# Fixed instruction order on four engines, with the expert prefetch re-placed, in a fused attention and mixture-of-experts kernel

A Trainium2 kernel in Tile, reviewed for correctness before it was run.

## The reference

~~~python
import numpy as np
import jax
import jax.numpy as jnp
def _softmax(x, axis=-1):
    return jax.nn.softmax(x, axis=axis)
def _gelu(x):
    return jax.nn.gelu(x, approximate=True)
def _silu(x):
    return jax.nn.silu(x)
def _sigmoid(x):
    return jax.nn.sigmoid(x)
def _layernorm(x, axis=-1, eps=1e-05):
    m = jnp.mean(x, axis=axis, keepdims=True)
    v = jnp.var(x, axis=axis, keepdims=True)
    return (x - m) / jnp.sqrt(v + eps)
def _scatter_add(tgt, idx, src, axis=0):
    return tgt.at[idx].add(src)
def _segment_sum(src, seg, n):
    return jax.ops.segment_sum(src, seg, n)
kernel_name = 'mk_prb_d1_jaxref_r8_d39e0a'
def setup_inputs(seed: int=0):
    np.random.seed(seed)
    _w = jnp.asarray
    def _L0_attn_setup():
        import jax, jax.numpy as jnp
        import numpy as np
        NUM_BUCKETS = 63
        def _rp_bucket(N):
            rel = jnp.arange(N)[None, :] - jnp.arange(N)[:, None]
            half = NUM_BUCKETS // 2
            return (jnp.clip(rel, -half, half) + half).astype(jnp.int32)
        key = jax.random.key(seed)
        ks = jax.random.split(key, 7)
        B, N, C, H = (4, 128, 128, 16)
        hd = C // H
        g = lambda k, shp, sc: jax.random.normal(k, shp, jnp.float32) * sc
        return {'x': g(ks[0], (B, N, C), 1.0), 'w_qkv': g(ks[1], (3 * C, C), C ** (-0.5)), 'w_proj': g(ks[2], (C, C), C ** (-0.5)), 'b_proj': jnp.zeros((C,), jnp.float32), 'rpe_q_table': g(ks[3], (H, hd, NUM_BUCKETS), 0.02), 'rpe_k_table': g(ks[4], (H, hd, NUM_BUCKETS), 0.02), 'rpe_v_table': g(ks[5], (H, NUM_BUCKETS, hd), 0.02)}
    _L0_attn_in = _L0_attn_setup()
    def _L0_ffn_setup():
        import jax, jax.numpy as jnp
        import numpy as np
        E = 64
        K = 6
        CAP = 64
        ROUTE_SCALE = 1.0
        key = jax.random.key(seed)
        ks = jax.random.split(key, 9)
        B, S, D, I = (2, 128, 128, 88)
        SI = 2 * I
        s = 0.02
        return {'x': jax.random.normal(ks[0], (B, S, D), jnp.float32), 'gate_w': jax.random.normal(ks[1], (E, D), jnp.float32) * s, 'gate_b': jnp.zeros((E,), jnp.float32), 'w1': jax.random.normal(ks[2], (E, I, D), jnp.float32) * s, 'w2': jax.random.normal(ks[3], (E, D, I), jnp.float32) * s, 'w3': jax.random.normal(ks[4], (E, I, D), jnp.float32) * s, 'ws1': jax.random.normal(ks[5], (SI, D), jnp.float32) * s, 'ws2': jax.random.normal(ks[6], (D, SI), jnp.float32) * s, 'ws3': jax.random.normal(ks[7], (SI, D), jnp.float32) * s}
    _L0_ffn_in = _L0_ffn_setup()
    _d = {'L0_attn_x': _L0_attn_in['x'], 'L0_attn_w_qkv': _L0_attn_in['w_qkv'], 'L0_attn_w_proj': _L0_attn_in['w_proj'], 'L0_attn_b_proj': _L0_attn_in['b_proj'], 'L0_attn_rpe_q_table': _L0_attn_in['rpe_q_table'], 'L0_attn_rpe_k_table': _L0_attn_in['rpe_k_table'], 'L0_attn_rpe_v_table': _L0_attn_in['rpe_v_table'], 'L0_ffn_gate_w': _L0_ffn_in['gate_w'], 'L0_ffn_gate_b': _L0_ffn_in['gate_b'], 'L0_ffn_w1': _L0_ffn_in['w1'], 'L0_ffn_w2': _L0_ffn_in['w2'], 'L0_ffn_w3': _L0_ffn_in['w3'], 'L0_ffn_ws1': _L0_ffn_in['ws1'], 'L0_ffn_ws2': _L0_ffn_in['ws2'], 'L0_ffn_ws3': _L0_ffn_in['ws3']}
    _x0 = _d['L0_attn_x']
    _d['L0_attn_x'] = jax.random.normal(jax.random.fold_in(jax.random.key(seed), 1), (4, 1024, 128), dtype=_x0.dtype)
    del _x0
    return _d
def reference(L0_attn_x, L0_attn_w_qkv, L0_attn_w_proj, L0_attn_b_proj, L0_attn_rpe_q_table, L0_attn_rpe_k_table, L0_attn_rpe_v_table, L0_ffn_gate_w, L0_ffn_gate_b, L0_ffn_w1, L0_ffn_w2, L0_ffn_w3, L0_ffn_ws1, L0_ffn_ws2, L0_ffn_ws3):
    def _L0_attn_ref(x, w_qkv, w_proj, b_proj, rpe_q_table, rpe_k_table, rpe_v_table):
        import jax, jax.numpy as jnp
        import numpy as np
        NUM_BUCKETS = 63
        def _rp_bucket(N):
            rel = jnp.arange(N)[None, :] - jnp.arange(N)[:, None]
            half = NUM_BUCKETS // 2
            return (jnp.clip(rel, -half, half) + half).astype(jnp.int32)
        B, N, C = x.shape
        H = rpe_k_table.shape[0]
        hd = C // H
        scale = hd ** (-0.5)
        qkv = (x @ w_qkv.T).reshape(B, N, 3, H, hd).transpose(2, 0, 3, 1, 4)
        q, k, v = (qkv[0] * scale, qkv[1], qkv[2])
        attn = jnp.einsum('bhid,bhjd->bhij', q, k)
        rp = _rp_bucket(N)
        idx = rp[None, None]
        qL = jnp.einsum('bhid,hdm->bhim', q, rpe_k_table)
        attn = attn + jnp.take_along_axis(qL, idx, axis=-1)
        kL = jnp.einsum('bhjd,hdm->bhjm', k * scale, rpe_q_table)
        attn = attn + jnp.swapaxes(jnp.take_along_axis(kL, idx, axis=-1), 2, 3)
        attn = jax.nn.softmax(attn, axis=-1)
        out = jnp.einsum('bhij,bhjd->bhid', attn, v)
        a_t = attn.transpose(2, 3, 0, 1)
        S = jax.vmap(lambda a, seg: jax.ops.segment_sum(a, seg, num_segments=NUM_BUCKETS))(a_t, rp)
        out = out + jnp.einsum('inbh,hnd->bhid', S, rpe_v_table)
        x_out = out.transpose(0, 2, 1, 3).reshape(B, N, C)
        return x_out @ w_proj.T + b_proj
    def _L0_ffn_ref(x, gate_w, gate_b, w1, w2, w3, ws1, ws2, ws3):
        import jax, jax.numpy as jnp
        import numpy as np
        E = 64
        K = 6
        CAP = 64
        ROUTE_SCALE = 1.0
        shape = x.shape
        D = shape[-1]
        xf = x.reshape(-1, D)
        T = xf.shape[0]
        scores = jax.nn.softmax(xf @ gate_w.T, axis=-1)
        _, idx = jax.lax.top_k(scores + gate_b, K)
        weights = jnp.take_along_axis(scores, idx, axis=1) * ROUTE_SCALE
        flat_e = idx.reshape(-1)
        order = jnp.argsort(flat_e)
        se = flat_e[order]
        counts = jnp.bincount(flat_e, length=E)
        starts = jnp.cumsum(counts) - counts
        pos = jnp.arange(T * K) - starts[se]
        tok = order // K
        xb = jnp.zeros((E, CAP, D), xf.dtype).at[se, pos].set(xf[tok], mode='drop')
        h = jax.nn.silu(jnp.einsum('ecd,eid->eci', xb, w1)) * jnp.einsum('ecd,eid->eci', xb, w3)
        yb = jnp.einsum('eci,edi->ecd', h, w2)
        valid = (pos < CAP).astype(xf.dtype)
        contrib = yb[se, jnp.minimum(pos, CAP - 1)]
        wf = weights.reshape(-1)[order] * valid
        y = jnp.zeros_like(xf).at[tok].add(contrib * wf[:, None])
        z = jax.nn.silu(xf @ ws1.T) * (xf @ ws3.T) @ ws2.T
        return (y + z).reshape(shape)
    x = L0_attn_x
    xn = _layernorm(x, axis=-1)
    x = x + _L0_attn_ref(xn, L0_attn_w_qkv, L0_attn_w_proj, L0_attn_b_proj, L0_attn_rpe_q_table, L0_attn_rpe_k_table, L0_attn_rpe_v_table) + _L0_ffn_ref(xn, L0_ffn_gate_w, L0_ffn_gate_b, L0_ffn_w1, L0_ffn_w2, L0_ffn_w3, L0_ffn_ws1, L0_ffn_ws2, L0_ffn_ws3)
    return x
_drawn_inputs = setup_inputs
def setup_inputs(seed=0):
    import zlib
    import numpy as np
    out = dict(_drawn_inputs(seed))
    spreads = {'L0_attn_b_proj': (0.0, 0.367), 'L0_ffn_gate_b': (0.0, 0.8)}
    factors = {'L0_attn_rpe_q_table': 39.96,
     'L0_attn_rpe_k_table': 64.0,
     'L0_attn_rpe_v_table': 16.493,
     'L0_ffn_gate_w': 8.0,
     'L0_ffn_w1': 8.0,
     'L0_ffn_w2': 8.0,
     'L0_ffn_w3': 8.0,
     'L0_ffn_ws1': 8.0,
     'L0_ffn_ws2': 8.0,
     'L0_ffn_ws3': 8.0}
    for name, (base, spread) in spreads.items():
        noise = np.random.default_rng([zlib.crc32(name.encode()), seed]).standard_normal(out[name].shape)
        drawn = base * np.exp(spread * noise) if base else spread * noise
        out[name] = jnp.asarray(drawn.astype(out[name].dtype))
    for name, factor in factors.items():
        out[name] = (out[name] * factor).astype(out[name].dtype)
    return out
~~~

## The kernel before

This version passed the check below.

~~~python
from contextlib import ExitStack
import numpy as np
import concourse.bass as bass
import concourse.tile as tile
from concourse import mybir
from concourse._compat import with_exitstack
F32 = mybir.dt.float32
I32 = mybir.dt.int32
AF = mybir.ActivationFunctionType
ALU = mybir.AluOpType
AX = mybir.AxisListType
P = 128
B, N, C = 4, 1024, 128
T = B * N
H, HD = 16, 8
PAD = 32
NP = N + 2 * PAD
SCALE = HD ** -0.5
EXT = 191
NEG = -1.0e30
E, TOPK, CAP, FI, SI = 64, 6, 64, 88, 176
UNITS = 16
SLOTS = 32
@with_exitstack
def attention_moe_kernel(ctx: ExitStack, tc: tile.TileContext, ins: dict, out: bass.AP):
    nc = tc.nc
    pe, act, dve, pool = nc.tensor, nc.scalar, nc.vector, nc.gpsimd
    ctx.enter_context(tc.manual_schedule(engines={mybir.EngineType.PE}))
    def mm(o, lhsT, rhs, start, stop=True):
        pe.matmul(o, lhsT, rhs, start=start, stop=stop, skip_group_check=True)
    def flip(o, in_, start):
        pe.matmul(o, in_, ident, start=start, stop=True, is_transpose=True, skip_group_check=True)
    cp = ctx.enter_context(tc.tile_pool(name="const", bufs=1))
    wk = ctx.enter_context(tc.tile_pool(name="work", bufs=2))
    ps2 = ctx.enter_context(tc.tile_pool(name="ps2", bufs=2, space=bass.MemoryType.PSUM))
    ps1 = ctx.enter_context(tc.tile_pool(name="ps1", bufs=3, space=bass.MemoryType.PSUM))
    pacc = ctx.enter_context(tc.tile_pool(name="acc", bufs=1, space=bass.MemoryType.PSUM))
    def psum(name):
        return ps2.tile([P, 2, 512], F32, tag="ps2", name=name)
    def bank(name):
        return ps1.tile([P, 512], F32, tag="ps1", name=name)
    def load(name, eng, src=None, shape=None, p=None):
        src = ins[name] if src is None else src
        t = (p or cp).tile(list(src.shape) if shape is None else shape, F32, tag=name, name=name)
        eng.dma_start(t, src)
        return t
    xacc = cp.tile([P, T // P, C], F32, name="xacc")
    x_t = ins["x"].rearrange("(n p) c -> p n c", p=P)
    for b in range(B):
        (nc.sync if b % 2 == 0 else nc.scalar).dma_start(xacc[:, 8 * b : 8 * b + 8, :], x_t[:, 8 * b : 8 * b + 8, :])
    ident = load("ident", nc.scalar)
    eps = cp.tile([P, 1], F32, name="eps")
    dve.memset(eps, 1e-5)
    mask_q = load("mask_q", nc.scalar)
    mask_k = load("mask_k", nc.scalar)
    mask_s = load("mask_s", nc.scalar)
    s_sel = load("s_sel", nc.scalar)
    scl_u = load("scl_u", nc.scalar)
    pat_u = load("pat_u", nc.scalar)
    pat_l = load("pat_l", nc.scalar)
    pat_k = load("pat_k", nc.scalar)
    wv = load("w_v", nc.sync)
    wp = load("w_proj", nc.sync)
    rv_ul = cp.tile([P, 2, 4, 36], F32, name="rv_ul")
    nc.sync.dma_start(rv_ul.rearrange("p a g r -> p (a g r)"), ins["rv_ul"].partition_broadcast(P))
    b_proj = cp.tile([P, C], F32, name="b_proj")
    nc.sync.dma_start(b_proj, ins["b_proj"].partition_broadcast(P))
    wq = cp.tile([P, 512], F32, name="wq")
    wkk = cp.tile([P, 512], F32, name="wkk")
    wqr = cp.tile([P, 1024], F32, name="wqr")
    wkr = cp.tile([P, 512], F32, name="wkr")
    with tc.tile_pool(name="setup", bufs=1) as sp:
        bm = load("head_mask", nc.sync, p=sp)
        tabs = load("tab_ends", nc.sync, p=sp)
        diff = sp.tile([P, 1], F32, name="diff")
        dve.tensor_sub(diff, tabs[:, 0:1], tabs[:, 1:2])
        for name, w_sb, w_rep, cols in (
            ("q", wq, wqr, ((9, tabs[:, 1:2]), (11, diff))),
            ("k", wkk, wkr, ((10, tabs[:, 2:3]), (12, tabs[:, 3:4]))),
        ):
            w_nat = load("w_" + name, nc.sync, p=sp)
            sel = load("sel_" + name, nc.scalar, p=sp)
            selv = sel.rearrange("p (h r) -> p h r", r=32)
            for r, s in cols:
                dve.tensor_scalar(selv[:, :, r], bm, s, SCALE, ALU.mult, ALU.mult)
            pw = psum("p_w" + name)
            mm(pw[:, 0, :], w_nat, sel, True)
            dve.tensor_copy(w_sb, pw[:, 0, :])
            rep = load("rep_" + name, nc.scalar, p=sp)
            for c in range(rep.shape[1] // 512):
                pw = psum(f"p_r{name}{c}")
                mm(pw[:, 0, :], w_nat, rep[:, 512 * c : 512 * c + 512], True)
                act.copy(w_rep[:, 512 * c : 512 * c + 512], pw[:, 0, :])
    xs_d = nc.dram_tensor("xs_rows", (T + 1, C + E), F32).ap()
    y_d = nc.dram_tensor("y_rows", (T + CAP, C), F32).ap()
    m_d = nc.dram_tensor("m_rows", (2, 4, N), F32).ap()
    s_d = nc.dram_tensor("s_rows", (2, 4, N), F32).ap()
    r_d = nc.dram_tensor("r_rows", (2, 4, N), F32).ap()
    def rows_of(d, b):
        return d[N * b : N * b + N, :].rearrange("(n p) c -> p n c", p=P)
    xnT = cp.tile([P, B, NP], F32, name="xnT")
    pool.memset(xnT[:, :, 0:PAD], 0.0)
    pool.memset(xnT[:, :, PAD + N : NP], 0.0)
    def layer_norm(b):
        mv = wk.tile([P, 8, 2], F32, tag="mv", name=f"mv{b}")
        for t in range(8):
            st = wk.tile([P, 6], F32, tag="st", name=f"st{b}_{t}", bufs=4)
            dve.bn_stats(st, xacc[:, 8 * b + t, :])
            dve.bn_aggr(mv[:, t, :], st)
        rstd = wk.tile([P, 8], F32, tag="rstd", name=f"rstd{b}")
        act.activation(rstd, mv[:, :, 1], AF.Sqrt, bias=eps)
        dve.reciprocal(rstd, rstd)
        px = psum(f"pxT{b}")
        xr = wk.tile([P, 8, C], F32, tag="et", name=f"xr{b}", bufs=4)
        for t in range(8):
            xn = xr[:, t, :]
            dve.tensor_scalar(xn, xacc[:, 8 * b + t, :], mv[:, t, 0:1], rstd[:, t : t + 1], ALU.subtract, ALU.mult)
            flip(px[:, t // 4, 128 * (t % 4) : 128 * (t % 4) + 128], xn, t % 4 == 0)
        xv = xacc[:, 8 * b : 8 * b + 8, :]
        pool.tensor_tensor(xv, xv, b_proj.unsqueeze(1).to_broadcast([P, 8, C]), ALU.add)
        nc.sync.dma_start(rows_of(xs_d, b)[:, :, 0:C], xr)
        act.copy(xnT[:, b, PAD : PAD + N], px.rearrange("p c i -> p (c i)"))
    gather_i = cp.tile([CAP, E], I32, name="gather_i")
    scatter_i = cp.tile([CAP, E], I32, name="scatter_i")
    def zero_rows():
        zero = wk.tile([P, 8, C], F32, tag="o", name="zero", bufs=1)
        pool.memset(zero, 0.0)
        nc.sync.dma_start(xs_d[T : T + 1, :], zero.rearrange("p n c -> p (n c)")[0:1, 0 : C + E])
        for b in range(B):
            nc.sync.dma_start(rows_of(y_d, b), zero)
        nc.sync.dma_start(y_d[T : T + CAP, :], zero[0:CAP, 0, :])
    def route(b, rp, key, gw, gb, back, tok_val, slot_c):
        pg = bank(f"pg{b}")
        for t in range(8):
            mm(pg[:, E * t : E * t + E], xnT[:, b, PAD + 128 * t : PAD + 128 * t + 128], gw, t == 0)
        lg = pg.rearrange("p (t e) -> p t e", e=E)
        sc = rp.tile([P, 8, E], F32, tag="sc", name=f"sc{b}")
        red = rp.tile([P, 2, 8], F32, tag="red", name=f"red{b}", bufs=2)
        dve.reduce_max(red[:, 0], lg, axis=AX.X)
        dve.tensor_tensor(sc, lg, red[:, 0].unsqueeze(2).to_broadcast([P, 8, E]), ALU.subtract)
        act.activation(sc, sc, AF.Exp)
        yield
        dve.tensor_reduce(red[:, 1], sc, axis=AX.X, op=ALU.add)
        dve.reciprocal(red[:, 1], red[:, 1])
        dve.tensor_tensor(sc, sc, red[:, 1].unsqueeze(2).to_broadcast([P, 8, E]), ALU.mult)
        nc.sync.dma_start(rows_of(xs_d, b)[:, :, C : C + E], sc)
        bi = rp.tile([P, 8, E], F32, tag="bi", name=f"bi{b}")
        mr = rp.tile([P, 8, E], F32, tag="mr", name=f"mr{b}")
        dve.tensor_tensor(bi, sc, gb.unsqueeze(1).to_broadcast([P, 8, E]), ALU.add)
        for k in range(TOPK):
            yield
            dve.reduce_max(red[:, 0], bi, axis=AX.X)
            dve.tensor_tensor(mr, bi, red[:, 0].unsqueeze(2).to_broadcast([P, 8, E]), ALU.is_equal)
            dve.tensor_tensor(mr, mr, back.unsqueeze(1).to_broadcast([P, 8, E]), ALU.mult)
            dve.reduce_max(red[:, 1], mr, axis=AX.X)
            dve.tensor_tensor(mr, mr, red[:, 1].unsqueeze(2).to_broadcast([P, 8, E]), ALU.is_equal)
            dve.scalar_tensor_tensor(bi, mr, NEG, bi, ALU.mult, ALU.add)
        yield
        dve.tensor_scalar(mr, bi, NEG / 2, None, ALU.is_lt)
        dve.tensor_tensor(mr, mr, tok_val[:, 8 * b : 8 * b + 8].unsqueeze(2).to_broadcast([P, 8, E]), ALU.mult)
        kr = slice(E * (b // 2), E * (b // 2) + E)
        pk = psum(f"pkey{b}")
        for t in range(8):
            mm(pk[kr, t // 4, 128 * (t % 4) : 128 * (t % 4) + 128], mr[:, t, :], ident, t % 4 == 0)
        act.copy(key[kr, N * (b % 2) : N * (b % 2) + N], pk[kr].rearrange("p c i -> p (c i)"))
        yield
    def slots(rp, key, slot_c):
        part = rp.tile([P, CAP], F32, name="part")
        both = rp.tile([E, 2, CAP], F32, name="both")
        first = rp.tile([E, CAP], F32, name="first")
        for k in range(CAP // 8):
            dve.max(part[:, 8 * k : 8 * k + 8], key)
            dve.match_replace(key, part[:, 8 * k : 8 * k + 8], key, 0.0)
            yield
        for k in range(2):
            nc.sync.dma_start(both[:, k, :], part[E * k : E * k + E, :])
        yield
        flat = both.rearrange("e k c -> e (k c)")
        for k in range(CAP // 8):
            dve.max(first[:, 8 * k : 8 * k + 8], flat)
            dve.match_replace(flat, first[:, 8 * k : 8 * k + 8], flat, 0.0)
        pf = bank("pfirst")
        mm(pf[0:CAP, 0:E], first, ident[0:E, 0:E], True)
        tok = rp.tile([CAP, E], F32, name="tok")
        miss = rp.tile([CAP, E], F32, name="miss")
        dve.tensor_scalar(tok, pf[0:CAP, 0:E], -1.0, float(T), ALU.mult, ALU.add)
        dve.tensor_scalar(miss, pf[0:CAP, 0:E], 0.0, slot_c, ALU.is_equal, ALU.mult)
        dve.tensor_copy(gather_i, tok)
        dve.tensor_tensor(miss, miss, tok, ALU.add)
        dve.tensor_copy(scatter_i, miss)
        yield
    def routing_setup(rp):
        gw = load("gate_w", nc.sync, p=rp)
        gb = rp.tile([P, E], F32, name="gb")
        nc.sync.dma_start(gb, ins["gate_b"].partition_broadcast(P))
        back = rp.tile([P, E], F32, name="back")
        nc.sync.dma_start(back, ins["back"].partition_broadcast(P))
        tok_val = load("tok_val", nc.sync, p=rp)
        slot_c = load("slot_c", nc.sync, p=rp)
        key = rp.tile([P, T // 2], F32, name="key")
        return key, gw, gb, back, tok_val, slot_c
    ws1 = load("ws1", nc.sync)
    ws3 = load("ws3", nc.sync)
    ws2 = load("ws2", nc.sync)
    def silu_mul(o, h1, h3):
        act.activation(o, h1, AF.Tanh, scale=0.5)
        dve.scalar_tensor_tensor(o, o, 1.0, h1, ALU.add, ALU.mult)
        dve.scalar_tensor_tensor(o, o, 0.5, h3, ALU.mult, ALU.mult)
    def load_experts(mp, q):
        es = slice(4 * q, 4 * q + 4)
        w1 = mp.tile([C, 4, FI], F32, tag="w1", name=f"w1_{q}")
        w3 = mp.tile([C, 4, FI], F32, tag="w3", name=f"w3_{q}")
        w2 = mp.tile([FI, 4, C], F32, tag="w2", name=f"w2_{q}")
        nc.sync.dma_start(w1, ins["w1"][:, es, :])
        nc.sync.dma_start(w3, ins["w3"][:, es, :])
        nc.sync.dma_start(w2, ins["w2"][:, es, :])
        xg = mp.tile([CAP, 4, C + E], F32, tag="xg", name=f"xg{q}")
        for e in range(4):
            pool.indirect_dma_start(
                out=xg[:, e, :], out_offset=None, in_=xs_d[:, :],
                in_offset=bass.IndirectOffsetOnAxis(ap=gather_i[:, 4 * q + e : 4 * q + e + 1], axis=0),
            )
        return w1, w3, w2, xg
    def experts(mp, q, w1, w3, w2, xg):
        px = bank(f"pxg{q}")
        for e in range(4):
            mm(px[:, CAP * e : CAP * e + CAP], xg[:, e, 0:C], ident[0:CAP, 0:CAP], e == 0)
        xgT = mp.tile([C, 4 * CAP], F32, tag="xgT", name=f"xgT{q}", bufs=1)
        dve.tensor_copy(xgT, px[:, 0 : 4 * CAP])
        yield
        ph = bank(f"ph{q}").rearrange("p (k x) -> p k x", k=2)
        for k, w in ((0, w1), (1, w3)):
            for e in range(4):
                mm(ph[0:FI, k, CAP * e : CAP * e + CAP], w[:, e, :], xgT[:, CAP * e : CAP * e + CAP], e == 0 and k == 0)
        hs = mp.tile([FI, 4 * CAP], F32, tag="hs", name=f"hs{q}", bufs=1)
        silu_mul(hs, ph[0:FI, 0, :], ph[0:FI, 1, :])
        yield
        py = bank(f"py{q}")
        yw = mp.tile([CAP, 4, C], F32, tag="yw", name=f"yw{q}", bufs=1)
        for e in range(4):
            mm(py[0:CAP, C * e : C * e + C], hs[:, CAP * e : CAP * e + CAP], w2[:, e, :], e == 0)
        x = C + 4 * q
        for e in range(4):
            dve.tensor_scalar_mul(yw[:, e, :], py[0:CAP, C * e : C * e + C], xg[:, e, x + e : x + e + 1])
        for e in range(4):
            pool.indirect_dma_start(
                out=y_d[:, :], out_offset=bass.IndirectOffsetOnAxis(ap=scatter_i[:, 4 * q + e : 4 * q + e + 1], axis=0),
                in_=yw[:, e, :], in_offset=None, compute_op=ALU.add,
            )
        yield
    def shared(mp, k):
        b, c = divmod(k, 2)
        xc = xnT[:, b, PAD + 512 * c : PAD + 512 * c + 512]
        zs = wk.tile([FI, 2, 512], F32, tag="zs", name=f"zs{k}", bufs=1)
        for f in range(2):
            pz = psum(f"pz{k}_{f}")
            for j, w in enumerate((ws1, ws3)):
                mm(pz[0:FI, j, :], w[:, FI * f : FI * f + FI], xc, True)
            silu_mul(zs[:, f, :], pz[0:FI, 0, :], pz[0:FI, 1, :])
            yield
        po = bank(f"pzo{k}")
        for t in range(4):
            for f in range(2):
                mm(po[:, C * t : C * t + C], zs[:, f, C * t : C * t + C], ws2[:, f, :], t == 0 and f == 0)
        xv = xacc[:, 8 * b + 4 * c : 8 * b + 4 * c + 4, :].rearrange("p n c -> p (n c)")
        dve.tensor_tensor(xv, xv, po, ALU.add)
        yield
    class Unit:
        pass
    def heads(p):
        return ((e, 2 * p + e) for e in range(2))
    def score_tables(hg):
        t1 = wk.tile([P, 2, 184], F32, tag="t1", name=f"t1_{hg}", bufs=1)
        t2 = wk.tile([P, 188], F32, tag="t2", name=f"t2_{hg}", bufs=1)
        for h in range(4):
            rk, rq = (bass.AP(ins[n].tensor, (4 * hg + h) * HD * EXT, [[EXT, HD], [1, EXT]]) for n in ("rk_ext", "rq_ext"))
            for r in range(8):
                o = 64 * (h % 2) + 8 * r
                nc.sync.dma_start(t1[o : o + 8, h // 2, :], rk[:, r : r + 184])
            for r in range(4):
                o = 32 * h + 8 * r
                nc.sync.dma_start(t2[o : o + 8, :], rq[:, r : r + 188])
        return t1, t2
    def value_table(hg):
        wt = wk.tile([P, 4, 512], F32, tag="wt", name=f"wt_{hg}", bufs=1)
        nc.sync.dma_start(wt, bass.AP(ins["rv_ext"].tensor, 4 * hg * EXT * HD, [[HD, P], [EXT * HD, 4], [1, 512]]))
        return wt
    one9 = cp.tile([P, 36], F32, name="one9")
    nc.scalar.dma_start(one9, ins["one9"].partition_broadcast(P))
    v0s = []
    for k in range(2):
        v0 = cp.tile([P, 2, 4, 32], F32, name=f"v0_{k}")
        pool.memset(v0, 0.0)
        v0s.append(v0)
    def project(u, U):
        hg, b = divmod(u, B)
        qu = wk.tile([P, N], F32, tag="qu", name=f"qu{u}")
        ql = wk.tile([P, N], F32, tag="ql", name=f"ql{u}")
        kf = wk.tile([P, NP], F32, tag="kf", name=f"kf{u}")
        qm = [wk.tile([P, N], F32, tag=f"qm{p}", name=f"qm{u}_{p}", bufs=1) for p in range(2)]
        km = wk.tile([P, NP], F32, tag="km", name=f"km{u}", bufs=1)
        for t in (kf, km):
            pool.memset(t[:, 0:PAD], 0.0)
            pool.memset(t[:, PAD + N : NP], 0.0)
        pv = [bank(f"pv{u}_{c}") for c in range(2)]
        wvg = wv[:, 36 * hg : 36 * hg + 36]
        windows = []
        for t in range(16):
            o = 36 * (t % 8)
            windows.append((pv[t // 8][:, o : o + 36], 64 * t, t % 8 == 0))
        for m in range(8):
            o = 288 + 36 * (m % 4)
            windows.append((pv[m // 4][:, o : o + 36], PAD + 128 * m, False))
        def rows(name, w, o, n_windows):
            p = psum(f"{name}{u}")
            for c in range(2):
                mm(p[:, c, :], w[:, o : o + 128], xnT[:, b, PAD + 512 * c : PAD + 512 * c + 512], True)
                for _ in range(n_windows // 2):
                    ov, k0, first = windows.pop(0)
                    mm(ov, xnT[:, b, k0 : k0 + 128], wvg, first)
            return lambda x: p.rearrange("p c (n x) -> p (c n) x", x=x)
        by = lambda t, x: t.rearrange("p (n x) -> p n x", x=x)
        bc = lambda m, n, x: m.unsqueeze(2).to_broadcast([P, n, x])
        pq = rows("pq", wq, 128 * hg, 4)
        dve.scalar_tensor_tensor(by(qu, 64), pq(64), scl_u, bc(pat_u, 16, 64), ALU.mult, ALU.add)
        dve.tensor_tensor(by(ql, 64), pq(64), bc(pat_l, 16, 64), ALU.add)
        pk = rows("pk", wkk, 128 * hg, 4)
        dve.tensor_tensor(by(kf[:, PAD : PAD + N], 32), pk(32), bc(pat_k, 32, 32), ALU.add)
        pk = rows("prk", wkr, 128 * hg, 4)
        dve.tensor_tensor(by(km[:, PAD : PAD + N], 4), pk(4), mask_k.unsqueeze(1).to_broadcast([P, 256, 4]), ALU.mult)
        for p in range(2):
            pq = rows(f"prq{p}", wqr, 256 * hg + 128 * p, 6)
            dve.tensor_tensor(by(qm[p], 8), pq(8), mask_q.unsqueeze(1).to_broadcast([P, 128, 8]), ALU.mult)
        vn = wk.tile([P, 16, 36], F32, tag="vn", name=f"vn{u}")
        vf = wk.tile([P, 2, 8, 36], F32, tag="vf", name=f"vf{u}")
        for c in range(2):
            dve.tensor_tensor(vn[:, 8 * c : 8 * c + 8], pv[c][:, 0:288].rearrange("p (n r) -> p n r", r=36),
                              one9.unsqueeze(1).to_broadcast([P, 8, 36]), ALU.add)
            far = pv[c][:, 288:432].rearrange("p (n r) -> p n r", r=36).unsqueeze(1).to_broadcast([P, 2, 4, 36])
            dve.tensor_tensor(vf[:, :, 4 * c : 4 * c + 4], far,
                              rv_ul[:, :, hg, :].unsqueeze(2).to_broadcast([P, 2, 4, 36]), ALU.add)
        v0 = v0s[u % 2]
        for a in range(2):
            pool.tensor_copy(v0[:, a, :, 0:9], vf[:, a, 0, :].rearrange("p (h r) -> p h r", r=9))
        U.qu, U.ql, U.kf, U.qm, U.km, U.vn, U.vf, U.v0 = qu, ql, kf, qm, km, vn, vf, v0
        U.mx = wk.tile([P, 3, 4, 8], F32, tag="mx", name=f"mx{u}")
        U.nt, U.kb = {}, {}
    def near_keys(u, U, tabs, p, gh):
        if gh == 0:
            U.kb[p] = wk.tile([P, 2, 8, P], F32, tag=f"kb{p}", name=f"kb{u}_{p}", bufs=1)
        pkb = psum(f"pkb{u}_{p}_{gh}")
        out = lambda e, par: pkb[64 * par : 64 * par + 64, e, :].rearrange("p (n w) -> p n w", w=64)
        for g16 in range(16):
            g = 16 * gh + g16
            for par in range(2):
                for e, h in heads(p):
                    r = slice(32 * h, 32 * h + 32)
                    kv = U.km[r, 64 * par : 64 * par + N].rearrange("p (n w) -> p n w", w=128)[:, :, 4 * g : 4 * g + 4]
                    mm(out(e, par)[:, :, 4 * g16 : 4 * g16 + 4], tabs[1][r, 124 - 4 * g : 188 - 4 * g], kv, g16 == 0)
        for n in range(8):
            for par in range(2):
                for e, h in heads(p):
                    r, i0 = slice(32 * h, 32 * h + HD), 128 * n + 64 * par
                    mm(out(e, par)[:, n, :], U.ql[r, i0 : i0 + 64], U.kf[r, i0 + 64 * gh : i0 + 64 * gh + 64], False)
        act.copy(U.kb[p][:, :, :, 64 * gh : 64 * gh + 64], pkb.rearrange("p e (n w) -> p e n w", w=64))
    def near_scores(u, U, tabs, p, c):
        pn = psum(f"pn{u}_{p}_{c}")
        for n4 in range(4):
            for e in range(2):
                flip(pn[:, e, 128 * n4 : 128 * n4 + 128], U.kb[p][:, e, 4 * c + n4, :], n4 == 0)
        tiles = lambda t: t.rearrange("p (t i) -> p t i", i=64)
        for g in range(8):
            for e in range(2):
                r = slice(64 * e, 64 * e + 64)
                mm(tiles(pn[:, e, :])[:, :, 8 * g : 8 * g + 8], tabs[0][r, p, 56 - 8 * g : 184 - 8 * g],
                   tiles(U.qm[p][r, 512 * c : 512 * c + 512])[:, :, 8 * g : 8 * g + 8], False)
        nt = wk.tile([P, 2, 512], F32, tag="nt", name=f"nt{u}_{p}_{c}", bufs=6)
        (act.copy if p else dve.tensor_copy)(nt, pn)
        if c == 0:
            pool.memset(nt[0:32, :, 0:64], NEG)
        else:
            pool.memset(nt[96:128, :, 448:512], NEG)
        U.nt[p, c] = nt
    def near_max(u, U, p, c):
        pt = psum(f"pt{u}_{p}_{c}")
        for n4 in range(4):
            for e in range(2):
                flip(pt[:, e, 128 * n4 : 128 * n4 + 128], U.nt[p, c][:, e, 128 * n4 : 128 * n4 + 128], True)
        dve.reduce_max(U.mx[:, 2, 2 * p : 2 * p + 2, 4 * c : 4 * c + 4],
                       pt.rearrange("p e (n w) -> p e n w", w=128), axis=AX.X)
    def far_max(u, U, n, p, half, wide):
        base, w = 128 * n, (N - 64) // 2
        parts = []
        for o, lhs, k0, k1 in ((0, U.ql, 0, base + 32), (base + 32, U.qu, base + 96, N)):
            s, t = max(o, half * w), min(o + k1 - k0, half * w + w)
            if s < t:
                parts.append((s - half * w, t - s, lhs, k0 + s - o))
        name = f"p1_{u}_{n}_{p}_{half}"
        both = psum(name) if wide else None
        p1 = [both[:, e, :] if wide else bank(f"{name}_{e}") for e in range(2)]
        def emit(o, width, lhs, k0):
            for e, h in heads(p):
                r = slice(32 * h, 32 * h + 32)
                mm(p1[e][:, o : o + width], lhs[r, base : base + 128], U.kf[r, PAD + k0 : PAD + k0 + width], True)
        def read():
            if wide:
                dve.reduce_max(U.mx[:, half, 2 * p : 2 * p + 2, n], both[:, :, 0:w], axis=AX.X)
                return
            for e, h in heads(p):
                dve.reduce_max(U.mx[:, half, h, n : n + 1], p1[e][:, 0:w], axis=AX.X)
        return [(x[1], lambda x=x: emit(*x)) for x in parts], read
    def max_rows(u, U):
        ng = wk.tile([P, 32], F32, tag="ng", name=f"ng{u}")
        dve.tensor_reduce(ng, U.mx.rearrange("p k h n -> p (h n) k"), axis=AX.X, op=ALU.max, negate=True)
        pm = bank(f"pm{u}")
        mm(pm[0:32, 0:128], ng, ident, True)
        ms = wk.tile([32, P], F32, tag="ms", name=f"ms{u}")
        act.copy(ms, pm[0:32, 0:128])
        d = m_d[u % 2]
        nc.sync.dma_start(d.rearrange("h (n i) -> (h n) i", i=P), ms)
        for q in (U.qu, U.ql):
            nc.sync.dma_start(q.rearrange("(h r) i -> h r i", r=32)[:, 8, :], d)
    def far_exp(u, U, c, m, p, slot):
        lo, hi = 512 * c, 512 * c + 512
        k0 = 128 * m
        parts = []
        for q, i0, i1 in ((U.qu, 0, k0 + 64), (U.ql, k0 + 64, N)):
            s, t = max(i0, lo), min(i1, hi)
            if s < t:
                parts.append((s, t, q))
        p2 = psum(f"p2_{u}_{c}_{m}_{p}")
        et = wk.tile([P, 2, 512], F32, tag="et", name=f"et{u}_{c}_{m}_{p}", bufs=4)
        def emit(s, t, q):
            for e, h in heads(p):
                r = slice(32 * h, 32 * h + 32)
                mm(p2[:, e, s - lo : t - lo], U.kf[r, PAD + k0 : PAD + k0 + 128], q[r, s:t], True)
        def read():
            act.activation(et, p2, AF.Exp)
            U.et[slot] = et
        return [(x[1] - x[0], lambda x=x: emit(*x)) for x in parts], read
    def far_values(u, U, c, m, et):
        lo, hi = 512 * c, 512 * c + 512
        k0 = 128 * m
        first = m == 0
        for a, i0, i1 in ((0, 0, k0 + 64), (1, k0 + 64, N)):
            s, t = max(i0, lo), min(i1, hi)
            if s >= t:
                continue
            for p in range(2):
                for e, h in heads(p):
                    v = U.v0[:, a, h, :] if m == 0 else U.vf[:, a, m, 9 * h : 9 * h + 9]
                    w = 32 if m == 0 else 9
                    mm(U.acc[32 * h : 32 * h + w, s - lo : t - lo], v, et[p][:, e, s - lo : t - lo], first)
            first = False
    def near_shift(u, U, c):
        for p in range(2):
            mb = wk.tile([P, 2, 512], F32, tag="mb", name=f"mb{u}_{p}_{c}", bufs=1)
            d = m_d[u % 2]
            nc.sync.dma_start(mb, bass.AP(d.tensor, (u % 2) * 4 * N + 2 * p * N + 512 * c, [[0, P], [N, 2], [1, 512]]))
            pool.tensor_tensor(U.nt[p, c], U.nt[p, c], mb, ALU.add)
    def near_exp(u, U, c):
        for p in range(2):
            act.activation(U.nt[p, c], U.nt[p, c], AF.Exp)
    def near_values(u, U, c, wt):
        pS = bank(f"pS{u}_{c}")
        for g in range(16):
            for h in range(4):
                en = U.nt[h // 2, c][:, h % 2, :].rearrange("p (t i) -> p t i", i=64)[:, :, 4 * g : 4 * g + 4]
                ov = pS[32 * h : 32 * h + 32, :].rearrange("p (t i) -> p t i", i=64)[:, :, 4 * g : 4 * g + 4]
                mm(ov, wt[:, h, 480 - 32 * g : 512 - 32 * g], en, g == 0)
        sm = wk.tile([P, 512], F32, tag="sm", name=f"sm{u}_{c}", bufs=1)
        dve.tensor_tensor(sm.rearrange("p (n r) -> p n r", r=4), pS.rearrange("p (n r) -> p n r", r=4),
                          mask_s.unsqueeze(1).to_broadcast([P, 128, 4]), ALU.mult)
        for t in range(8):
            for h in range(4):
                mm(U.acc[32 * h : 32 * h + 9, 64 * t : 64 * t + 64], U.vn[:, 8 * c + t, 9 * h : 9 * h + 9],
                   U.nt[h // 2, c][:, h % 2, 64 * t : 64 * t + 64], False)
        return sm
    def finish(u, U):
        hg, b = divmod(u, B)
        o, k = U.o, u % 2
        nc.sync.dma_start(s_d[k], o.rearrange("(h r) i -> h r i", r=32)[:, 8, :])
        rs = wk.tile([P, 32], F32, tag="rs", name=f"rs{u}")
        flat = lambda d: d.rearrange("h (q x) -> (h q) x", x=32)
        nc.sync.dma_start(rs, flat(s_d[k]))
        yield
        dve.reciprocal(rs, rs)
        nc.sync.dma_start(flat(r_d[k]), rs)
        rb = wk.tile([P, N], F32, tag="rb", name=f"rb{u}", bufs=1)
        nc.sync.dma_start(rb, bass.AP(r_d.tensor, k * 4 * N, [[N, 4], [0, 32], [1, N]]))
        yield
        pool.tensor_tensor(o, o, rb, ALU.mult)
        yield
        pp = psum(f"pp{u}")
        for t in range(8):
            mm(pp[:, t // 4, 128 * (t % 4) : 128 * (t % 4) + 128], o[:, 128 * t : 128 * t + 128], wp[:, hg, :], t % 4 == 0)
        xv = xacc[:, 8 * b : 8 * b + 8, :].rearrange("p n c -> p (n c)")
        dve.tensor_tensor(xv, xv, pp.rearrange("p c i -> p (c i)"), ALU.add)
        yield
    route_ctx = ExitStack()
    rp = route_ctx.enter_context(tc.tile_pool(name="route", bufs=1))
    layer_norm(0)
    routing = routing_setup(rp)
    units = [Unit() for _ in range(UNITS)]
    tabs, wts = {0: score_tables(0)}, {}
    mp = None
    loaded = {}
    def side(u):
        if u < 0:
            zero_rows()
            for b in range(1, B):
                layer_norm(b)
                yield
        elif u < 4:
            yield from route(u, rp, *routing)
            if u == 3:
                yield from slots(rp, routing[0], routing[5])
        k = u - 5
        if 3 < u < 12:
            for q in (2 * k + 2, 2 * k + 3):
                loaded[q] = load_experts(mp, q)
        if 0 <= k < 8:
            for q in (2 * k, 2 * k + 1):
                yield from experts(mp, q, *loaded.pop(q))
            yield from shared(mp, k)
    def woven(*lists):
        done, at = [0] * len(lists), [0] * len(lists)
        while True:
            left = [j for j in range(len(lists)) if at[j] < len(lists[j])]
            if not left:
                return
            j = min(left, key=lambda j: done[j])
            width, emit = lists[j][at[j]]
            emit()
            done[j] += width
            at[j] += 1
    plan = {1: "a00", 3: "a01", 5: "a10", 7: "a11", 9: "b00", 11: "b10", 13: "c00", 15: "c10",
            19: "b01", 21: "b11", 23: "c01", 25: "c11", 0: "f", 6: "f", 10: "f", 14: "f"}
    def period(u):
        U = units[u] if u >= 0 else None
        V = units[u + 1] if u + 1 < UNITS else None
        far = [(n, half, p) for n in range(8) for half in range(2) for p in range(2)]
        done = finish(u - 1, units[u - 1]) if u > 0 else iter(())
        other = side(u)
        if U:
            U.et = {}
        def values(j):
            c, m = divmod(j, 8)
            if m == 0:
                U.acc = pacc.tile([P, 512], F32, tag="acc", name=f"acc{u}_{c}")
            far_values(u, U, c, m, (U.et.pop(2 * j), U.et.pop(2 * j + 1)))
        def leave(c, sm):
            mm(U.acc, s_sel, sm, False)
            if c == 0:
                U.o = wk.tile([P, N], F32, tag="o", name=f"o{u}", bufs=1)
            act.copy(U.o[:, 512 * c : 512 * c + 512], U.acc)
        for k in range(SLOTS):
            lists, reads = [], []
            if U:
                c, m, p = k // 16, (k // 2) % 8, k % 2
                x, r = far_exp(u, U, c, m, p, k)
                lists.append(x)
                reads.append(r)
            if V and (U or k % 2 == 0):
                for n, half, p in far[k : k + 1] if U else far[k : k + 2]:
                    x, r = far_max(u + 1, V, n, 1 - p, half, not U and p == 0)
                    lists.append(x)
                    reads.append(r)
            woven(*lists)
            for r in reads:
                r()
            step = plan.get(k)
            if step is None:
                next(other, None)
            elif step == "f":
                next(done, None)
            elif V:
                p, c = int(step[1]), int(step[2])
                if step[0] == "c":
                    near_max(u + 1, V, p, c)
                else:
                    {"a": near_keys, "b": near_scores}[step[0]](u + 1, V, tabs[(u + 1) // B], p, c)
            if U:
                if k in (1, 6):
                    near_shift(u, U, k // 6)
                if k in (12, 27):
                    near_exp(u, U, k // 27)
                if k % 2 == 1 and k > 2:
                    values((k - 3) // 2)
                if k == 17:
                    sm = near_values(u, U, 0, wts[u // B])
                if k == 18:
                    leave(0, sm)
        for _ in other:
            pass
        if U:
            sm = near_values(u, U, 1, wts[u // B])
            values(15)
            leave(1, sm)
        if V:
            max_rows(u + 1, V)
        if u + 2 < UNITS:
            project(u + 2, units[u + 2])
            if (u + 2) % B == 0:
                tabs[(u + 2) // B] = score_tables((u + 2) // B)
        if V and (u + 1) % B == 0:
            wts[(u + 1) // B] = value_table((u + 1) // B)
    project(0, units[0])
    for u in range(-1, UNITS):
        period(u)
        if u == 3:
            route_ctx.close()
            mp = ctx.enter_context(tc.tile_pool(name="moe", bufs=2))
    for _ in finish(UNITS - 1, units[UNITS - 1]):
        pass
    for b in range(B):
        xv = xacc[:, 8 * b : 8 * b + 8, :]
        y = wk.tile([P, 8, C], F32, tag="et", name=f"y{b}", bufs=4)
        nc.sync.dma_start(y, rows_of(y_d, b))
        pool.tensor_tensor(xv, xv, y, ALU.add)
        nc.sync.dma_start(rows_of(out, b), xv)
def constants():
    f = np.float32
    p = np.arange(P)
    d = {"ident": np.eye(P, dtype=f)}
    h8, d8 = p // HD, p % HD
    sel = np.zeros((P, 512), f)
    sel[p, 32 * h8 + d8] = 1.0
    d["sel_k"] = sel
    d["sel_q"] = sel * f(SCALE)
    d["head_mask"] = (h8[:, None] == np.arange(H)[None, :]).astype(f)
    col = lambda n: np.arange(H * n)[None, :]
    rep = lambda n: ((col(n) // n == h8[:, None]) & (col(n) % 8 == d8[:, None])).astype(f)
    d["rep_k"] = rep(32)
    d["rep_q"] = rep(64) * f(SCALE)
    res = lambda n: (np.arange(n)[None, :] == n - 1 - (h8 % n)[:, None]).astype(f)
    d["mask_q"] = res(8)
    d["mask_k"] = res(4) * f(SCALE)
    d["mask_s"] = res(4)
    d["s_sel"] = ((p[:, None] // 32 == p[None, :] // 32) & (d8[:, None] == p[None, :] % 32)).astype(f)
    r = p % 32
    d["scl_u"] = (r != 11).astype(f)[:, None]
    r = r[:, None]
    tile_of = np.where(r - 13 == np.arange(16)[None, :], f(NEG), f(0.0))
    d["pat_u"] = ((r == 10) + tile_of).astype(f)
    d["pat_l"] = ((r == 12) + tile_of).astype(f)
    o = np.arange(32)[None, :] - (2 * (r - 13) - 1)
    d["pat_k"] = (np.isin(r, (8, 9, 11)) | ((r >= 13) & (r < 29) & (o >= 0) & (o < 4))).astype(f)
    d["tok_val"] = (T - (P * np.arange(T // P)[None, :] + p[:, None])).astype(f)
    d["one9"] = (np.arange(36) % 9 == 8).astype(f)
    d["back"] = E - np.arange(E, dtype=f)
    d["slot_c"] = np.arange(CAP, dtype=f)[:, None]
    return d
def layouts(a):
    d = {}
    d["x"] = a["L0_attn_x"].reshape(T, C)
    w = a["L0_attn_w_qkv"]
    d["w_q"], d["w_k"] = w[0:C], w[C : 2 * C]
    d["w_v"] = np.pad(w[2 * C :].T.reshape(C, H, HD), ((0, 0), (0, 0), (0, 1))).reshape(C, H * 9)
    wp = a["L0_attn_w_proj"].T.reshape(4, 4, HD, C)
    d["w_proj"] = np.pad(wp, ((0, 0), (0, 0), (0, 24), (0, 0))).reshape(4, P, C).transpose(1, 0, 2)
    d["b_proj"] = a["L0_attn_b_proj"]
    rq, rk, rv = (a[f"L0_attn_rpe_{n}_table"] for n in "qkv")
    d["tab_ends"] = np.stack([rk[:, :, 0], rk[:, :, 62], rq[:, :, 0], rq[:, :, 62]], -1).reshape(P, 4)
    ext = (EXT - 63) // 2
    d["rk_ext"] = np.pad(rk, ((0, 0), (0, 0), (ext, ext)), mode="edge")
    d["rq_ext"] = np.pad(rq, ((0, 0), (0, 0), (ext, ext)), mode="edge")
    d["rv_ext"] = np.pad(rv, ((0, 0), (ext, ext), (0, 0)), mode="edge")
    rv9 = np.pad(rv, ((0, 0), (0, 0), (0, 1)), constant_values=1.0)
    d["gate_w"], d["gate_b"] = a["L0_ffn_gate_w"].T, a["L0_ffn_gate_b"]
    for n in ("w1", "w2", "w3"):
        d[n] = a["L0_ffn_" + n].transpose(2, 0, 1)
    d["ws1"], d["ws3"] = a["L0_ffn_ws1"].T, a["L0_ffn_ws3"].T
    d["ws2"] = a["L0_ffn_ws2"].T.reshape(2, FI, C).transpose(1, 0, 2)
    d["rv_ul"] = np.stack([rv9[:, 62], rv9[:, 0]]).reshape(288)
    return d
def kernel(**inputs):
    import concourse.bacc as bacc
    from concourse.bass_utils import run_bass_kernel_spmd
    nc = bacc.Bacc("TRN2", target_bir_lowering=False, num_devices=1)
    arrays, ins = {}, {}
    for name, v in {**layouts(inputs), **constants()}.items():
        v = np.ascontiguousarray(v)
        arrays["in_" + name] = v
        ins[name] = nc.dram_tensor("in_" + name, v.shape, mybir.dt.from_np(v.dtype), kind="ExternalInput").ap()
    out = nc.dram_tensor("out_0", (T, C), F32, kind="ExternalOutput").ap()
    with tile.TileContext(nc) as tc:
        attention_moe_kernel(tc, ins, out)
    r = run_bass_kernel_spmd(nc, [arrays], core_ids=[0])
    return r.results[0]["out_0"].reshape(B, N, C)
~~~

## The change

The kernel already pins TensorE to the order in which the code is written. This version pins ScalarE, VectorE and GpSimd as well, so that the hand-made 32-slot interleaving decides what each engine does next. Expert weights and gathered rows are still fetched two groups ahead. The fetch of group `q + 2` now follows the work of group `q`, which is where its buffers come free.

~~~diff
--- before.py
+++ after.py
@@ -24,9 +24,10 @@
 @with_exitstack
 def attention_moe_kernel(ctx: ExitStack, tc: tile.TileContext, ins: dict, out: bass.AP):
     nc = tc.nc
     pe, act, dve, pool = nc.tensor, nc.scalar, nc.vector, nc.gpsimd
-    ctx.enter_context(tc.manual_schedule(engines={mybir.EngineType.PE}))
+    et = mybir.EngineType
+    ctx.enter_context(tc.manual_schedule(engines={et.PE, et.Activation, et.DVE, et.Pool}))
     def mm(o, lhsT, rhs, start, stop=True):
         pe.matmul(o, lhsT, rhs, start=start, stop=stop, skip_group_check=True)
     def flip(o, in_, start):
         pe.matmul(o, in_, ident, start=start, stop=True, is_transpose=True, skip_group_check=True)
@@ -515,14 +516,16 @@
             yield from route(u, rp, *routing)
             if u == 3:
                 yield from slots(rp, routing[0], routing[5])
         k = u - 5
-        if 3 < u < 12:
-            for q in (2 * k + 2, 2 * k + 3):
+        if u == 4:
+            for q in range(2):
                 loaded[q] = load_experts(mp, q)
         if 0 <= k < 8:
             for q in (2 * k, 2 * k + 1):
                 yield from experts(mp, q, *loaded.pop(q))
+                if q + 2 < E // 4:
+                    loaded[q + 2] = load_experts(mp, q + 2)
             yield from shared(mp, k)
     def woven(*lists):
         done, at = [0] * len(lists), [0] * len(lists)
         while True:
~~~

## The check

The check is the build for the chip, then a run in the instruction-level simulator with its race detector on. The run must end, and the outputs must be finite and agree with the reference within bounds. The ways it can end:

A. it passes
B. a data race: two accesses to the same memory (SBUF, PSUM or DRAM) that nothing orders, a PSUM bank conflict among them
C. a semaphore race: a wait that different increments can meet, or an increment or clear that is not ordered with a wait and can change what the wait sees
D. deadlock or hang: instructions wait on each other for ever, whether the build finds the cycle, the simulator stops, or the run times out
E. NaN or inf turns up in an output or on the way
F. wrong values: finite, but they differ from the reference by more than the check allows
G. a read of memory that was never written or still holds another tile's data, or an access out of bounds
H. the build refuses the kernel: no space, an operand or instruction that the hardware rules do not allow, or a check of the builder such as low-precision accumulation
I. the chip stops the program with an error

## The review, before the run

**What the change can break.** With four engines pinned, a tile's first write must not be emitted before the last access of the tile whose slot it takes, if that access needs, directly or through other engines, that write or something queued behind it on its own engine. If it is, a pinned engine stops ahead of work that freeing the slot needs. Data dependencies follow emission order anyway. So each rotating tag needs a check.

**Expert pool (`bufs=2`).** In the old place, `load_experts` for groups 2 and 3 was emitted before `experts(0)`. The gather into `xg2` would then precede group 0's scatters on Pool and its `tensor_scalar_mul` reads of `xg`, which blocks once Pool is pinned.
- Now `u == 4` loads 0 and 1, and `loaded[q + 2] = load_experts(mp, q + 2)` runs after `experts(q)`. At most two groups are live.
- `q + 2 < E // 4` stops at 15. Every `loaded.pop(q)` has its entry.
- `mp` is set after period 3, before `side(4)` runs.
- `xgT`, `hs`, `yw` and `zs` have one buffer each, and the generators use them in strict sequence.

**`et`, four buffers.** Slot k writes `et_k`. For even k, `et_{k-4}` was consumed by `values` at k-1; for odd k, at k-2. The peak is four, at odd k just before `values`. The last pair goes in `values(15)`, before the next period. `xr` and `y` share the tag outside these loops.

**`nt`, six buffers.** Four tiles come from the previous period, plus new ones at k=9 and 11, making six. The writes at k=19 and 21 need the c=0 pair, last read by `near_values` at k=17. This fits exactly.

**`o`, one buffer.** `leave(0)` writes it at k=18. `finish(u-1)` makes its four steps at k=0, 6, 10 and 14, so the last read is at 14.

**`acc`, one bank.** `leave(0, sm)` at k=18 precedes the new `acc` in `values(8)` at k=19. `sm` is read by `leave` before its next write.

**Unit tiles.** `project(u + 2)` comes at the end of period u.
- `qu`, `ql`, `kf`, `vn`, `vf` and `v0` of unit u had their last reads in that period.
- The single-buffered `qm` and `km` of unit u+1 were last read at k=21 and k=7.
- `kb` is written at k=1 to 7 and read through 21.
- `t1`, `t2` and `wt` are replaced only after the last unit of the head group.
- `mb` and `rb` are each consumed before the next write.

**PSUM.** Two pairs, three single banks and one accumulator make eight banks, as the Trainium skill's "PSUM — Partial Sum Buffer" page allows. TensorE order is unchanged, because the moved block has no matmul. Each `ps2` and `ps1` tile has its readers emitted before the allocation that reuses its slot. In `project`, the two `pv` banks stay open but nothing else takes `ps1`. Start flags are untouched.

**Races.** Tile still generates the semaphores. Gathers read `xs_d` after routing finishes in period 3. Scatters into `y_d` keep their order and their tracked dependencies. The "GPSIMD Engine Reference" page of the Trainium skill warns that consecutive Pool instructions are not a barrier between cores. Pinning order does not remove Tile's waits.

**Names and values.** The new outer `et` is shadowed only by a local in `far_exp` and a parameter in `far_values`; `U.et` is an attribute. The updates of `xacc` keep their order, so numerics do not move. Pool declarations are the same, so space is the same.

**Least trusted place.** The exact fits of `et` and `nt` under pinned ACT, DVE and Pool order deserve the least trust. One misplaced reader could stop the build. The counts close, and every wait found points backwards in emission order.

Chances: A 82%, B 4%, C 1%, D 8%, E 1%, F 1%, G 1%, H 2%, I 0%.

Forecast: A

## The result

The version passed the check. It also gave the right result on a Trainium2 chip.

## An earlier try

An earlier version of this change deadlocked:

~~~text
DeadlockException: Deadlock detected!
Tile t2_2_11609 (needed by I-11618, InstDMACopy from kernel.py::283) is waiting for a slot of tag 't2' of pool 'work' (bufs=1); all of that tag's slots are held by t2_1_5622.
Tile t1_2_11608 (needed by I-11610, InstDMACopy from kernel.py::280) is waiting for a slot of tag 't1' of pool 'work' (bufs=1); all of that tag's slots are held by t1_1_5621.
Tile wt_2_13175 (needed by I-13176, InstDMACopy from kernel.py::287) is waiting for a slot of tag 'wt' of pool 'work' (bufs=1); all of that tag's slots are held by wt_1_7158.
Tile mb5_1_1_9060 (needed by I-9061, InstDMACopy from kernel.py::460) is waiting for a slot of tag 'mb' of pool 'work' (bufs=1); all of that tag's slots are held by mb5_0_1_9057.
Tile w1_3_8744 (needed by I-8747, InstDMACopy from kernel.py::215) is waiting for a slot of tag 'w1' of pool 'moe' (bufs=2); all of that tag's slots are held by w1_1_7334, w1_2_8725.
Tile w3_3_8745 (needed by I-8748, InstDMACopy from kernel.py::216) is waiting for a slot of tag 'w3' of pool 'moe' (bufs=2); all of that tag's slots are held by w3_1_7335, w3_2_8726.
[cut]
~~~

From that version to this one:

~~~diff
--- before.py
+++ after.py
@@ -517,12 +517,14 @@
             if u == 3:
                 yield from slots(rp, routing[0], routing[5])
         k = u - 5
-        if 3 < u < 12:
-            for q in (2 * k + 2, 2 * k + 3):
+        if u == 4:
+            for q in range(2):
                 loaded[q] = load_experts(mp, q)
         if 0 <= k < 8:
             for q in (2 * k, 2 * k + 1):
                 yield from experts(mp, q, *loaded.pop(q))
+                if q + 2 < E // 4:
+                    loaded[q + 2] = load_experts(mp, q + 2)
             yield from shared(mp, k)
     def woven(*lists):
         done, at = [0] * len(lists), [0] * len(lists)
~~~

## Which parts matter

Each of these was run through the same check:

- the change without its part at lines 28 to 28 (from `ctx.enter_context(tc.manual_schedule(engines={mybir.EngineType.PE}))`) of the kernel before: passed the check
- the change without its part at lines 519 to 520 (from `if 3 < u < 12:`) of the kernel before: passed the check

## Why

**What the runs decide.** With four engines pinned and the old load place, the build ended in "Deadlock detected!". With four engines pinned and the new place, it passes. With only TensorE pinned and the new place, it also passes. The kernel before, with only TensorE pinned and the old place, passed too. So, of the two pinnings run, the old load place failed only with the wider one.

**Where GpSimd stood in the earlier try.** `side(u)` advances at slots that `plan` leaves out: 2, 4, 8, 12, 16, 17, 18 and so on. In period 5, Pool's order is then:
- slot 1: `near_shift` for c=0;
- slot 2: four gathers for group 2 and four for group 3;
- slot 6: `near_shift` for c=1;
- slot 8: group 0's scatters;
- slot 9: the memset of `nt`.

The message has `mb5_1_1` waiting while `mb5_0_1` holds the only slot. That is the slot-6 call between its two halves. Both c=0 tiles had been freed, so Pool stood after slot 1. The only Pool work between slot 1 and the slot-6 addition is the eight gathers.

**Which gather closes the cycle.** Group 2's gather waits for `xg` of group 0. That tile is last read by `dve.tensor_scalar_mul(yw[:, e, :], ...)` at slot 8, and nothing on the way there needs the stopped Pool. This is a stall that ends.

Group 3's gather waits for `xg` of group 1, last read by the same line at slot 17. Two chains lead from there back to Pool work queued behind the gather:
- `yw` has `bufs=1`, so group 1's `yw` needs group 0's scatters from slot 8.
- TensorE, in code order, must pass `near_max` at slot 13 before group 1's matmuls with `w1` and `w3` at slot 16. `near_max` reads an `nt` that Pool's slot-9 memset must finish.

The other lines fit. `w1_3` waits while `w1_1` is held, because group 1's slot-16 matmuls, which read it, were never reached.

**The left-out run agrees.** Without the part at lines 519 to 520 but with four engines pinned, the check passed. The inserted reload must have stayed, since without it this would be the earlier try. Groups 2 and 3 are then fetched at slot 2 as before, and fetched again after `experts(q)`.

The early copies are replaced in `loaded` and never read, so each frees its slot once it is written. Group 3's early gather can take the slot that group 2's early copy left, and need not wait for group 1. That version is wasteful but has no cycle. It keeps group 2's early gather and passes, so that gather alone was not the fault.

**Why this version holds.** `loaded[q + 2] = load_experts(mp, q + 2)` follows all of `experts(q)`. The slot it needs was last read earlier in code order, and group q's scatters already stand ahead of it on Pool. At most two groups are live against `bufs=2`.

**Other tight counts.**
- `et` peaks at four of four at an odd slot from 3 on, before `values((k - 3) // 2)`.
- `nt` reaches six of six at slot 11. Slots 19 and 21 reuse the c=0 pair read by `near_values` at slot 17. Moving that call past slot 19 would ask for a seventh tile (not run).
- `o` is last read at slot 14 in `finish`, and `leave(0, sm)` writes the next one at slot 18.

**Not settled.** The message is cut and its printed lines name no `xg` tile. The cycle comes from the code, the `mb` and `w1` lines and the left-out run. No run here measures time or probes the `et` and `nt` margins.

## On a chip

This version also gave the right result on a Trainium2 chip, so for this run the question is closed. In general, fixed program order on GpSimd does not order its eight cores against each other, so a Pool instruction that reads partitions another core wrote in the preceding Pool instruction still needs a semaphore wait. That rests on the Trainium skill's "GPSIMD Engine Reference" page; the chip run showed no fault from the waits here, though one right result does not prove them sufficient.

## The review in hindsight

The forecast was right. The deciding step was the expert pool: the review asked what the old place would do under a pinned Pool, and then checked that at most two groups are live now.

One detail is wrong. It said "The gather into `xg2` would then precede group 0's scatters on Pool and its `tensor_scalar_mul` reads of `xg`, which blocks once Pool is pinned." That gather only stalls, since VectorE reaches those reads at slot 8 without Pool. The run that kept this early gather passed. The cycle runs through group 3's gather, which needs group 1's `xg`, while group 0's scatters and the slot-9 memset queue behind it. Following the wait on to `yw` with `bufs=1` and to `near_max` would have shown it.

## What to carry to other kernels

When more engines are pinned to code order, look for every prefetch whose slot is freed by work written later. Follow that wait through each pinned engine: it deadlocks if the freeing work, directly or through other engines, needs the prefetch itself or something queued behind it on its own engine. Placing the prefetch after the last use of the buffer it replaces removed the cycle here. Waiters in a deadlock message may be far downstream, so use the tiles they name to locate where each engine stopped.
